# A change to a kernel

A Trainium2 kernel in raw Bass. Each change is traced through the code before it is run; then its result is given, and at the end why.

## The inputs

From the reference program:

~~~python
kernel_name = 'mk_decoder_preln_d1_seqx_r2_f0b5b6'
~~~

The reference program's inputs, by name, type and shape:

~~~text
x: float32 [2, 2048, 512]
ctx_1024: float32 [2, 77, 512]
L0_attn_W_q: float32 [512, 512]
L0_attn_W_k: float32 [512, 512]
L0_attn_W_v: float32 [512, 512]
L0_attn_W_o: float32 [512, 512]
L0_ffn_weights: float32 [512, 512]
L0_ffn_scale: float32 [512]
L0_ffn_bias: float32 [512]
~~~

## The kernel

This version passes the check below. Parts that the changes do not touch are left out, as marked.

~~~python
from contextlib import ExitStack
import numpy as np
import concourse.bass as bass
from concourse import mybir
F32 = mybir.dt.float32
F16 = mybir.dt.float16
ALU = mybir.AluOpType
ACT = mybir.ActivationFunctionType
AX_X = mybir.AxisListType.X
P = 128
B, S, D = 2, 2048, 512
H = 16
DK = D // H
T = 77
NTOK = B * S
CH = D // P
BLK = 512
TB = BLK // P
NBLK = NTOK // BLK
WS = 64.0
EPS = 1e-5
CLIP = 100.0
SM_SCALE = 1.0 / float(np.sqrt(np.float32(DK)))
KT = S // P
UQ = 1024
NU = B * H * S // UQ
# ... lines 27 to 35 stand in the diff
        return
    eng.wait_ge(sem, count)
def apart(eng, passed, *waits):
    for sem, c in waits:
        after(eng, sem, c)
    eng.sem_inc(passed)
def decoder_layer(nc, x, ctx_in, wq, wk, wv, wo, wf, fscale, fbias, ident_in, cos_in, sin_in, out):
    r_scr = nc.dram_tensor("r_scr", (2, UQ), F32, kind="Internal").ap()
    q_scr = nc.dram_tensor("q_scr", (B, 2, D, S), F16, kind="Internal").ap()
    k_scr = nc.dram_tensor("k_scr", (B, 2, D, S), F16, kind="Internal").ap()
    att_scr = nc.dram_tensor("att_scr", (B, D, S), F32, kind="Internal").ap()
    x_t = x.rearrange("b (n t p) d -> b n p t d", t=TB, p=P)
    x_s = x.rearrange("b (n t p) d -> b n p t d", t=TBLK // P, p=P)
    out_s = out.rearrange("b (n t p) d -> b n p t d", t=TBLK // P, p=P)
    with ExitStack() as top:
        def sb(name, shape, dt, st=top):
            return st.enter_context(nc.sbuf_tensor(name, shape, dt))
        def sem(name, st=top):
            return st.enter_context(nc.semaphore(name))
# ... lines 55 to 69 stand in the diff
        ctxr = sb("ctxr", [T, B, 2, D], F16)
# ... lines 71 to 128 stand in the diff
        self.fsc, self.fbi = fsc, fbi
        self.ctx_in, self.w_dram, self.fscale, self.fbias = ctx_in, (wo, wf), fscale, fbias
        self.sb, self.st = sb, st
        self.w_in = [sem(f"late_w_in{i}", st) for i in range(2)]
        self.c_in, self.sc_in = sem("c_in", st), sem("sc_in", st)
        self.signed = sem("signed", st)
        self.turned = sem("late_turned", st)
        self.hi_done, self.lo_done = sem("late_hi", st), sem("late_lo", st)
        self.c_hi = sem("c_hi", st)
        self.jobs = [("wo", c) for c in range(CH)] + [("ctx", b) for b in range(B)] + [("wf", c) for c in range(CH)]
        self.bank0, self.nbank = 0, 6
    def buffers(self, st):
        self.wraw = self.sb("late_wraw", [P, 2, CH, D], F32, st)
        self.craw = self.sb("craw", [T, B, D], F32, st)
    def bank(self, j):
        return self.bank0 + j % self.nbank
    def dst(self, j, half):
        m, c = self.jobs[j]
        if m == "wo":
            return self.wT["wo"][:, half, c, :]
        if m == "wf":
            return self.wfT[:, c, :]
        return self.ctxT[:, c, half, :, :]
    def src(self, j):
        bank = self.ps[:, self.bank(j), :]
        return bank.rearrange("p (c t) -> p c t", c=CH)[:, :, 0:T] if self.jobs[j][0] == "ctx" else bank
    def load(self, sp):
        for i, w in enumerate(self.w_dram):
            sp.dma_start(self.wraw[:, i, :, :], w.rearrange("(o p) i -> p o i", p=P)).then_inc(self.w_in[i], 16)
        sp.dma_start(self.craw[:, :, :], self.ctx_in.rearrange("b t d -> t b d")).then_inc(self.c_in, 16)
        for t, w in ((self.fsc, self.fscale), (self.fbi, self.fbias)):
            sp.dma_start(t[:, :], w.rearrange("(a d) -> a d", a=1).broadcast_to([P, D])).then_inc(self.sc_in, 16)
    def turn(self, pe):
        ps, ident = self.ps, self.ident
        for j, (m, c) in enumerate(self.jobs):
# ... lines 164 to 172 left out
            for o in range(CH):
                if m == "ctx":
                    ins = pe.transpose(ps[:, self.bank(j), o * P:o * P + T], self.craw[:, c, o * P:(o + 1) * P], ident[0:T, 0:T])
                else:
                    ins = pe.transpose(ps[:, self.bank(j), o * P:(o + 1) * P], self.wraw[:, 0 if m == "wo" else 1, o, c * P:(c + 1) * P],
                                       ident[:, :])
            ins.then_inc(self.turned, 1)
    def high(self, act):
        for j, (m, _) in enumerate(self.jobs):
            act.wait_ge(self.turned, j + 1)
            act.activation(self.dst(j, 0), self.src(j), ACT.Copy, scale=1.0 if m == "wf" else WS).then_inc(self.hi_done, 1)
    def early(self, act, dve):
        if act is not None:
            act.wait_ge(self.c_in, 16)
            for b in range(B):
                act.activation(self.ctxr[:, b, 0, :], self.craw[:, b, :], ACT.Copy, scale=WS).then_inc(self.c_hi, 1)
        if dve is not None:
            dve.wait_ge(self.w_in[1], 16)
            dve.tensor_scalar(self.wraw[:, 1, :, :], self.wraw[:, 1, :, :], 0.0, 0.5, ALU.is_ge, ALU.subtract).then_inc(self.signed, 1)
# ... lines 192 to 195 left out
            dve.tensor_scalar(self.fsc[:, :], self.fsc[:, :], 2.0, None, ALU.mult)
    def low(self, dve):
        for j, (m, _) in enumerate(self.jobs):
# ... lines 199 to 207 stand in the diff
        mv = sb("mv", [P, TB, 2], F32, st)
        var = sb("var", [P, TB], F32, st)
        std = sb("std", [P, TB], F32, st)
        rstd = sb("rstd", [P, TB], F32, st)
# ... lines 212 to 217 stand in the diff
        var_ok = sem("var_ok", st)
        std_ok = sem("std_ok", st)
        rstd_ok = sem("rstd_ok", st)
        normed = sem("normed", st)
        turned = sem("turned1", st)
# ... lines 223 to 231 left out
        stored = [sem(f"stored{i}", st) for i in range(2)]
        vps = sem("vps", st)
        v_ok = sem("v_ok", st)
        dve_passed = sem("dve_passed", st)
# ... lines 236 to 241 stand in the diff
            with eng.Fori(1, NBLK // 2) as i:
                for b in range(B):
                    body(i, b)
# ... lines 245 to 250 stand in the diff
                        g = NT * n + o
                        m, c0 = columns(o)
                        scr = (q_scr, k_scr)[m]
                        for half, ok in ((0, phi), (1, plo)):
                            sp.wait_ge(ok, g + 1)
                            sp.dma_start(scr[b, half, c0:c0 + P, bass.ds(i * BLK, BLK)],
                                         pair[:, o % 2, half, :]).then_inc(stored[o % 2], 16)
                def load(i, b):
                    n = 2 * i + b
                    sp.wait_ge(normed, TB * (n - 1))
                    sp.dma_start(xin[:, b, :, :], x_t[b, i]).then_inc(x_in[b], 16)
                with sp.Fori(0, NBLK // 2 - 1) as i:
# ... lines 263 to 275 stand in the diff
                def variance(i, b):
                    n = 2 * i + b
                    apart(dve, dve_passed, (stats, TB * (n + 1)))
                    for t in range(TB):
                        dve.bn_aggr(mv[:, t, :], stat[:, t, :]).then_inc(aggr, 1)
                    dve.wait_ge(aggr, TB * (n + 1))
# ... lines 282 to 286 left out
                def normalise(i, b, t):
# ... lines 288 to 290 left out
                    dve.tensor_scalar(xh[:, t, :], xin[:, b, t, :], mv[:, t, 0:1], rstd[:, t:t + 1],
                                      ALU.subtract, ALU.mult).then_inc(normed, 1)
# ... lines 293 to 298 left out
                def low(i, b):
                    n = 2 * i + b
# ... lines 301 to 307 stand in the diff
                            g, q = NT * n + o, NT // 2 * n + o // 2
                            dve.wait_ge(raw_ok, g + 1)
                            after(dve, phi, g - 3)
                            after(dve, plo, g - 3)
                            dve.tensor_tensor(prod[:, o // 2 % 2, EC, :], raw[:, o % 4, :], cos[:, bass.ds(i * BLK, BLK)],
                                              ALU.mult).then_inc(ec_ok, 1)
                        if 2 <= o < NT + 2:
# ... lines 315 to 320 left out
                            dve.tensor_tensor(prod[:, r // 2 % 2, into, :], prod[:, r // 2 % 2, into, :], prod[:, r // 2 % 2, other, :],
                                              ALU.add if e else ALU.subtract).then_inc(ro_ok, 1)
                        if o >= 3:
                            r = o - 3
                            dve.wait_ge(phi, NT * n + r + 1)
                            dve.tensor_tensor(pair[:, r % 2, 1, :], prod[:, r // 2 % 2, (EC, OC)[r % 2], :], pair[:, r % 2, 0, :],
                                              ALU.subtract).then_inc(plo, 1)
# ... lines 328 to 337 stand in the diff
                    rope(i - 1, 1, (i, 1))
                    low(i, 1)
                    rope(i, 0, None if last else (i + 1, 0))
# ... lines 341 to 347 stand in the diff
                    n = 2 * i + b
                    pe.wait_ge(normed, TB * (n + 1))
                    for c in range(CH):
                        g = CH * n + c
                        after(pe, xhi, g - 1)
                        after(pe, xlo, g - 1)
                        for t in range(TB):
                            ins = pe.transpose(ps[:, c % 2, t * P:(t + 1) * P], xh[:, t, c * P:(c + 1) * P], ident[:, :])
                        ins.then_inc(turned, 1)
                def three(dst, lhs, rhs):
                    k = 0
                    for c in range(CH):
                        for a, r in ((0, 0), (0, 1), (1, 0)):
# ... lines 361 to 390 stand in the diff
                    n = 2 * i + b
                    act.wait_ge(var_ok, n + 1)
                    act.activation(std[:, :], var[:, :], ACT.Sqrt).then_inc(std_ok, 1)
                def high(i, b):
                    n = 2 * i + b
                    after(act, vps, TB * (n - 1))
                    for c in range(CH):
                        act.wait_ge(turned, CH * n + c + 1)
                        act.activation(xT[:, b, 0, c, :], ps[:, c % 2, :], ACT.Copy).then_inc(xhi, 1)
                def split(g, o):
                    act.wait_ge(ro_ok, g + 1)
# ... lines 402 to 408 stand in the diff
                        act.wait_ge(proj, g + 1)
                        after(act, prod_ok, 3 * (NT // 2 * n + o // 2 - 1))
                        after(act, ec_ok, NT // 2 * n + o // 2 - 1)
                        act.activation(raw[:, o % 4, :], ps[:, 2 + o % 2, :], ACT.Copy, scale=1.0 / WS).then_inc(raw_ok, 1)
                        if o >= 2:
                            split(g - 2, o - 2)
                        if o == 6 and following:
                            root(*following)
# ... lines 417 to 429 stand in the diff
                    evacuate(i - 1, 1, (i, 1))
                    high(i, 1)
                    evacuate(i, 0, None if last else (i + 1, 0))
# ... lines 433 to 439 stand in the diff
                def body(i, b):
                    n = 2 * i + b
                    for o in range(0, NT, 2):
                        g, q = NT * n + o, NT // 2 * n + o // 2
                        even, odd = raw[:, o % 4, :], raw[:, o % 4 + 1, :]
                        apart(pool, pool_passed, (raw_ok, g + 1), (ro_ok, g - 2))
                        pool.tensor_tensor(prod[:, o // 2 % 2, ES, :], even, sin[:, bass.ds(i * BLK, BLK)], ALU.mult).then_inc(prod_ok, 1)
                        apart(pool, pool_passed, (raw_ok, g + 2), (phi, g - 2), (plo, g - 2))
# ... lines 448 to 491 stand in the diff
        d8_in = sem("d8_in", st)
        r8_ok = sem("r8_ok", st)
        r8_out = sem("r8_out", st)
        rb_in = sem("rb_in", st)
# ... lines 496 to 504 stand in the diff
            with eng.Fori(1, NHEAD // 2 - 1) as it:
                for s in range(ITER):
# ... lines 507 to 514 stand in the diff
        with nc.Block() as block:
            @block.gpsimd
            def _(pool):
                pool.memset(ones[:, :], 1.0).then_inc(init, 1)
                pool.wait_ge(init, 1)
                pool.memset(ks[MR:MR + 1, :, :], 1.0).then_inc(init, 1)
                pool.wait_ge(init, 2)
                def step(it, s):
                    k, u = s % KT, UNITS * it + s // KT
                    if k in POOL_TILES[1:]:
                        n = POOL_TILES.index(k)
                        pool.wait_ge(ex, ITER * it + s + 1)
# ... lines 527 to 530 left out
                        else:
                            after(pool, ps_p, NPA * u + n - 1)
                            first = acc
                        pool.tensor_tensor(acc, first, pr[:, s % NP, :], ALU.add).then_inc(ps_p, 1)
# ... lines 535 to 554 stand in the diff
                    sp.wait_ge(r8_ok, u + 1)
                    sp.dma_start(r_scr[p].rearrange("(p e) -> p e", p=P), r8[:, :]).then_inc(r8_out, 16)
                    sp.wait_ge(r8_out, 16 * (u + 1))
                    for j in range(4):
                        sp.dma_start(rb[j * DK:(j + 1) * DK, :],
                                     r_scr[p:p + 1, j * QB:(j + 1) * QB].broadcast_to([DK, QB])).then_inc(rb_in, 16)
                def store_att(b, i, w):
                    u = UNITS * (H // 2 * b + i) + w
                    par, uh = w // UH, w % UH
                    invert(u, w % 2)
                    sp.wait_ge(on_ok, u + 1)
                    for j in range(4):
# ... lines 567 to 592 stand in the diff
                        heads(b, i, False)
                    heads(b, H // 2 - 1, b == B - 1)
                sp.wait_ge(at_out, 64 * NU)
# ... lines 596 to 629 stand in the diff
                        ins = pe.matmul(ps[:, SC + 2 * (s % 2) + j, :], ks[:, par, k * P:(k + 1) * P], qs[:, par, q0:q0 + 512],
                                        start=True, stop=True)
                    ins.then_inc(sc, 1)
                def values(it, s):
                    g = ITER * it + s
                    par, k = head_of(s), s % KT
                    if s % HS == 0:
                        pe.wait_ge(v_copied, 2 * it + par + 1)
# ... lines 638 to 640 left out
                    for j in range(4):
                        ins = pe.matmul(ps[DK * j:DK * j + DK, OV, 0:QB], vh[:, par, k, :], pr[:, s % NP, j * QB:(j + 1) * QB],
                                        start=(k == 0), stop=(k == KT - 1), skip_group_check=True,
                                        tile_position=(0, DK * j))
                    if k not in POOL_TILES:
                        ins = row_sums(pr[:, s % NP, :])
                    ins.then_inc(pv, 1)
# ... lines 648 to 651 left out
                def row_sums(p):
                    for j in range(4):
                        ins = pe.matmul(ps[DK * j:DK * j + DK, OV, QB:2 * QB], ones[:, :], p[:, j * QB:(j + 1) * QB],
                                        start=False, stop=False, skip_group_check=True, tile_position=(0, DK * j))
                    return ins
# ... lines 657 to 675 stand in the diff
                def evacuate(u, p):
                    act.wait_ge(rs_all, u)
                    after(act, on_ok, u - 2)
                    act.activation(od[:, p, :], ps[:, OV, :], ACT.Copy).then_inc(od_ok, 1)
                def copy(it, par):
                    apart(act, passed, (pv, HS * (2 * it + par - 1)))
                    act.activation(vh[:, par, :, :], v_all[:, 2 * it + par, :, :], ACT.Copy).then_inc(v_copied, 1)
# ... lines 683 to 698 left out
                late.early(act, None)
                sweep(act, step)
                evacuate(NU, 1)
# ... lines 702 to 733 stand in the diff
                    after(dve, r8_out, 16 * (u - 1))
                    dve.reciprocal(r8[:, :], d8[:, :]).then_inc(r8_ok, 1)
                def normalise(it, w):
                    u = UNITS * it + w + 1
                    dve.wait_ge(rb_in, 64 * u)
# ... lines 739 to 755 stand in the diff
                late.low(dve)
                normalise(NHEAD // 2 - 1, 3)
def tail(nc, sb, sem, ps, wT, wfT, ctxT, ctxr, ident, fsc, fbi, x_s, att_scr, out_s):
    TT = TBLK // P
    NB = NTOK // TBLK
    G = 4
    HC = CH // 2
    with ExitStack() as st:
        xin = sb("xin3", [P, 2, TT, D], F32, st)
# ... lines 765 to 779 left out
        x_in = [sem(f"x_in3{p}", st) for p in range(2)]
# ... lines 781 to 783 left out
        turned = {g: sem(f"turned_{g}", st) for g in "BD"}
# ... lines 785 to 797 left out
        A_BANK, C_BANK, D_BANK, H_BANK = 6, 4, 4, 0
        T_BANK = {"D": 0, "B": 2}
        SPLITS = ((0, 0), (1, 0), (0, 1))
        class Slot:
            def __init__(self, k, r):
                self.k, self.r = k, r
# ... lines 804 to 817 left out
        with nc.Block() as block:
            @block.sync
            def _(sp):
                def load_attention(sl, off):
                    if blk := sl.block(off):
                        m, b, i, _ = blk
# ... lines 824 to 827 left out
                def load_x(sl, off):
                    if blk := sl.block(off):
                        m, b, i, _ = blk
# ... lines 831 to 837 left out
                def body(sl):
                    load_attention(sl, -2)
                    load_x(sl, -2)
                    store(sl)
# ... lines 842 to 887 left out
                        tiles("D", D_BANK, m, lambda t: [(xT2[:, a, c, t * P:(t + 1) * P], wfT[:, c, :])
                                                         for c in range(CH) for a in (0, 1)])
# ... lines 890 to 911 left out
                def high(g, sl, off, dst):
                    if not (blk := sl.block(off)):
                        return
                    for c in range(HC):
                        act.wait_ge(turned[g], HC * blk[0] + c + 1)
                        act.activation(dst[:, 0, 2 * c:2 * c + 2, :], ps[:, T_BANK[g] + c, :].rearrange("p (a t) -> p a t", a=2),
                                       ACT.Copy).then_inc(t_hi[g], 1)
# ... lines 919 to 940 left out
                def low(g, sl, off, dst):
                    if not (blk := sl.block(off)):
                        return
                    for c in range(HC):
                        dve.wait_ge(t_hi[g], HC * blk[0] + c + 1)
                        dve.tensor_tensor(dst[:, 1, 2 * c:2 * c + 2, :], ps[:, T_BANK[g] + c, :].rearrange("p (a t) -> p a t", a=2),
                                          dst[:, 0, 2 * c:2 * c + 2, :], ALU.subtract).then_inc(t_lo[g], 1)
# ... lines 948 to 986 left out
                            dve.wait_ge(tile["D"], TT * m + t + 1)
                            dve.tensor_tensor(y[:, b, t, :], ps[:, D_BANK + t, :], fsc[:, :], ALU.mult).then_inc(taken["D"], 1)
# ... lines 989 to 1000 left out
                def body(sl):
                    attention(sl, -1)
                    if blk := sl.block(3):
                        m, b, i, ring = blk
                        for t in range(TT):
                            n = TT * m + t
                            pool.wait_ge(taken["D"], n + 1)
                            pool.tensor_tensor(y[:, b, t, :], y[:, b, t, :], fbi[:, :], ALU.add).then_inc(biased, 1)
                            apart(pool, pool_passed, (biased, n + 1))
                            pool.tensor_scalar(y[:, b, t, :], y[:, b, t, :], CLIP, -CLIP, ALU.min, ALU.max).then_inc(clipped, 1)
                            pool.wait_ge(clipped, n + 1)
                            pool.tensor_tensor(y[:, b, t, :], y[:, b, t, :], xr[:, ring, t, :], ALU.add).then_inc(final, 1)
# ... lines 1013 to 1018 left out
    ident = np.eye(P, dtype=f)
# ... lines 1020 to 1038 left out
~~~

## The check

Each version is built for the chip and then run in the instruction-level simulator with its race detector on. The run must end, and the outputs must be finite and agree with the reference within bounds. A version can fail by a data race, a semaphore race, a deadlock, NaN or inf, wrong values, a read of memory that it has not written, or a refusal by the build. The simulator fills memory that was never written with NaN and refuses most reads of bytes that still belong to an earlier tile. The race detector takes semaphore waits and drains, with what follows from them, as order. Queue order serves between TensorE's matmuls and transposes, except in the row-tile case below; on another engine it does not order a compute instruction's write after an earlier compute instruction's read, whatever the distance. It also counts as data races, when nothing orders them, two engines on one PSUM bank and 32-partition quadrant, reads included; two matmuls from different row tiles of one tiling mode into one bank and quadrant; and two Pool instructions in which different Q7 cores both read or both write the same 16 partitions, the cores being counted from each operand's start partition. A wait on an engine's compute instruction covers its earlier compute instructions. Most reads of SBUF or PSUM bytes last written under another tensor's name are refused, padding included.

## Change 1, to the kernel above

~~~diff
--- before.py
+++ after.py
@@ -27,9 +27,15 @@
 NSTEP = NU * KT
 SR = 3 * DK
 MR = SR
-AHEAD = 22
+AHEAD = 24
 NP = 8
 POOL_TILES = (0, 1, 3, 4, 6, 7, 9, 10, 12, 13)
+UH = S // UQ
+QT = UQ // P
+KB = S // 512
+HS = UH * KT
+ITER = 2 * HS
+UNITS = ITER // KT
 TBLK = 256
 def after(eng, sem, count):
     if isinstance(count, int) and count <= 0:
@@ -55,15 +61,8 @@
         ps = top.enter_context(nc.psum_tensor("ps", [P, 8, 512], F32))
         ident = sb("ident", [P, P], F32)
         v_all = sb("v_all", [P, B * H, KT, DK], F32)
-        with ExitStack() as st:
-            wT = {m: sb(f"{m}T", [P, 2, CH, D], F16, st) for m in ("wq", "wk", "wv")}
-            cos = sb("cos", [P, S], F32, st)
-            sin = sb("sin", [P, S], F32, st)
-            xin = sb("xin", [P, 2, TB, D], F32, st)
-            tab_in = sem("tab_in", st)
-            x_in = [sem(f"x_in{i}", st) for i in range(2)]
-            weights(nc, sb, sem, ps, wT, ident, cos, sin, xin, tab_in, x_in, wq, wk, wv, x_t, ident_in, cos_in, sin_in)
-            project(nc, sb, sem, ps, wT, ident, v_all, cos, sin, xin, tab_in, x_in, x_t, q_scr, k_scr)
+        mxs = Maxima(sb, sem, ps, ident, q_scr, k_scr, top)
+        project(nc, sb, sem, ps, ident, v_all, mxs, x_t, (wq, wk, wv), ident_in, cos_in, sin_in, q_scr, k_scr)
         wT = {"wo": sb("woT", [P, 2, CH, D], F16)}
         wfT = sb("wfT", [P, CH, D], F16)
         ctxT = sb("ctxT", [P, B, 2, CH, T], F16)
@@ -71,58 +70,46 @@
         fsc = sb("fsc", [P, D], F32)
         fbi = sb("fbi", [P, D], F32)
         late = late_weights(sb, sem, ps, wT, wfT, ctxT, ctxr, ident, fsc, fbi, ctx_in, wo, wf, fscale, fbias, top)
-        attend(nc, sb, sem, ps, ident, v_all, q_scr, k_scr, r_scr, att_scr, late)
+        attend(nc, sb, sem, ps, v_all, mxs, r_scr, att_scr, late)
         tail(nc, sb, sem, ps, wT, wfT, ctxT, ctxr, ident, fsc, fbi, x_s, att_scr, out_s)
-def weights(nc, sb, sem, ps, wT, ident, cos, sin, xin, tab_in, x_in, wq, wk, wv, x_t, ident_in, cos_in, sin_in):
-    with ExitStack() as st:
-        wraw = sb("wraw", [P, 3, CH, D], F32, st)
-        w_in = [sem(f"w_in{i}", st) for i in range(3)]
-        id_in = sem("id_in", st)
-        turned = sem("turned", st)
-        hi_done = sem("hi_done", st)
-        lo_done = sem("lo_done", st)
-        NB = 8
-        mats = ("wq", "wk", "wv")
-        jobs = [(m, c) for m in range(3) for c in range(CH)]
-        def dst(j, half):
-            m, c = jobs[j]
-            return in_order(m, wT[mats[m]][:, half, c, :], "p (e r) -> p e r")
-        def src(j):
-            return in_order(jobs[j][0], ps[:, j % NB, :], "p (r e) -> p e r")
-        def in_order(m, a, pattern):
-            return a.rearrange(pattern, e=2) if m < 2 else a
-        with nc.Block() as block:
-            @block.sync
-            def _(sp):
-                sp.dma_start(ident[:, :], ident_in).then_inc(id_in, 16)
-                for i, w in enumerate((wq, wk, wv)):
-                    sp.dma_start(wraw[:, i, :, :], w.rearrange("(o p) i -> p o i", p=P)).then_inc(w_in[i], 16)
-                for b in range(B):
-                    sp.dma_start(xin[:, b, :, :], x_t[b, 0]).then_inc(x_in[b], 16)
-                sp.dma_start(cos[:, :], cos_in).then_inc(tab_in, 16)
-                sp.dma_start(sin[:, :], sin_in).then_inc(tab_in, 16)
-            @block.tensor
-            def _(pe):
-                pe.wait_ge(id_in, 16)
-                for j, (m, c) in enumerate(jobs):
-                    if c == 0:
-                        pe.wait_ge(w_in[m], 16)
-                    if j >= NB:
-                        pe.wait_ge(hi_done, j - NB + 1)
-                        pe.wait_ge(lo_done, j - NB + 1)
-                    for o in range(CH):
-                        ins = pe.transpose(ps[:, j % NB, o * P:(o + 1) * P], wraw[:, m, o, c * P:(c + 1) * P], ident[:, :])
-                    ins.then_inc(turned, 1)
-            @block.scalar
-            def _(act):
-                for j in range(len(jobs)):
-                    act.wait_ge(turned, j + 1)
-                    act.activation(dst(j, 0), src(j), ACT.Copy, scale=WS).then_inc(hi_done, 1)
-            @block.vector
-            def _(dve):
-                for j in range(len(jobs)):
-                    dve.wait_ge(hi_done, j + 1)
-                    dve.scalar_tensor_tensor(dst(j, 1), src(j), WS, dst(j, 0), ALU.mult, ALU.subtract).then_inc(lo_done, 1)
+class Weights:
+    BANKS = (2, 3, 4, 5, 6, 7)
+    def __init__(self, sb, sem, ps, ident, raw, dram, st):
+        self.T = [sb(f"w{m}T", [P, 2, CH, D], F16, st) for m in "qkv"]
+        self.ps, self.ident, self.raw, self.dram = ps, ident, raw, dram
+        self.w_in = [sem(f"w_in{i}", st) for i in range(3)]
+        self.turned = sem("w_turned", st)
+        self.hi_done = sem("w_hi", st)
+        self.lo_done = sem("w_lo", st)
+    def in_order(self, m, a, pattern):
+        return a.rearrange(pattern, e=2) if m < 2 else a
+    def dst(self, m, c, half):
+        return self.in_order(m, self.T[m][:, half, c, :], "p (e r) -> p e r")
+    def src(self, m, c):
+        return self.in_order(m, self.ps[:, self.bank(m, c), :], "p (r e) -> p e r")
+    def bank(self, m, c):
+        return self.BANKS[(CH * m + c) % len(self.BANKS)]
+    def load(self, sp, m):
+        sp.dma_start(self.raw[m], self.dram[m].rearrange("(o p) i -> p o i", p=P)).then_inc(self.w_in[m], 16)
+    def turn(self, pe, m):
+        pe.wait_ge(self.w_in[m], 16)
+        for c in range(CH):
+            j = CH * m + c
+            after(pe, self.hi_done, j - len(self.BANKS) + 1)
+            after(pe, self.lo_done, j - len(self.BANKS) + 1)
+            for o in range(CH):
+                ins = pe.transpose(self.ps[:, self.bank(m, c), o * P:(o + 1) * P], self.raw[m][:, o, c * P:(c + 1) * P],
+                                   self.ident[:, :])
+            ins.then_inc(self.turned, 1)
+    def high(self, act, m):
+        for c in range(CH):
+            act.wait_ge(self.turned, CH * m + c + 1)
+            act.activation(self.dst(m, c, 0), self.src(m, c), ACT.Copy, scale=WS).then_inc(self.hi_done, 1)
+    def low(self, dve, m):
+        for c in range(CH):
+            dve.wait_ge(self.hi_done, CH * m + c + 1)
+            dve.scalar_tensor_tensor(self.dst(m, c, 1), self.src(m, c), WS, self.dst(m, c, 0), ALU.mult, ALU.subtract)\
+                .then_inc(self.lo_done, 1)
 class late_weights:
     def __init__(self, sb, sem, ps, wT, wfT, ctxT, ctxr, ident, fsc, fbi, ctx_in, wo, wf, fscale, fbias, st):
         self.ps, self.wT, self.wfT, self.ctxT, self.ctxr, self.ident = ps, wT, wfT, ctxT, ctxr, ident
@@ -199,9 +186,12 @@
             if m != "wf":
                 dve.wait_ge(self.hi_done, j + 1)
                 dve.scalar_tensor_tensor(self.dst(j, 1), self.src(j), WS, self.dst(j, 0), ALU.mult, ALU.subtract).then_inc(self.lo_done, 1)
-def project(nc, sb, sem, ps, wT, ident, v_all, cos, sin, xin, tab_in, x_in, x_t, q_scr, k_scr):
+def project(nc, sb, sem, ps, ident, v_all, mxs, x_t, w_dram, ident_in, cos_in, sin_in, q_scr, k_scr):
     NT = 2 * CH
     with ExitStack() as st:
+        cos = sb("cos", [P, S], F32, st)
+        sin = sb("sin", [P, S], F32, st)
+        xin = sb("xin", [P, 2, TB, D], F32, st)
         xh = sb("xh", [P, TB, D], F32, st)
         xT = sb("xT", [P, 2, 2, CH, BLK], F16, st)
         stat = sb("stat", [P, TB, 6], F32, st)
@@ -212,6 +202,10 @@
         raw = sb("raw", [P, 4, BLK], F32, st)
         prod = sb("prod", [P, 2, 4, BLK], F32, st)
         EC, OS, OC, ES = range(4)
+        wt = Weights(sb, sem, ps, ident, (prod[:, 0, :, :], prod[:, 1, :, :], raw[:, :, :]), w_dram, st)
+        id_in = sem("id_in", st)
+        tab_in = sem("tab_in", st)
+        x_in = [sem(f"x_in{i}", st) for i in range(2)]
         pair = sb("pair", [P, 2, 2, BLK], F16, st)
         stats = sem("stats", st)
         aggr = sem("aggr", st)
@@ -236,6 +230,10 @@
         pool_passed = sem("pool_passed", st)
         def columns(o):
             return o // CH, (o % 2) * (D // 2) + (o % CH) // 2 * P
+        def v_bank(t, last):
+            return t % 2 if last else 6 + t % 2
+        def steps_beside(o):
+            return range(2 * (o - 1), 2 * o) if 1 <= o <= AHEAD // 2 else ()
         def loop(eng, body):
             for b in range(B):
                 body(0, b)
@@ -245,6 +243,14 @@
         with nc.Block() as block:
             @block.sync
             def _(sp):
+                sp.dma_start(ident[:, :], ident_in).then_inc(id_in, 16)
+                wt.load(sp, 0)
+                sp.dma_start(xin[:, 0, :, :], x_t[0, 0]).then_inc(x_in[0], 16)
+                wt.load(sp, 1)
+                sp.dma_start(xin[:, 1, :, :], x_t[1, 0]).then_inc(x_in[1], 16)
+                wt.load(sp, 2)
+                sp.dma_start(cos[:, :], cos_in).then_inc(tab_in, 16)
+                sp.dma_start(sin[:, :], sin_in).then_inc(tab_in, 16)
                 def body(i, b):
                     n = 2 * i + b
                     for o in range(NT):
@@ -263,13 +269,18 @@
                     for b in range(B):
                         load(i + 1, b)
                         body(i, b)
-                for b in range(B):
-                    body(NBLK // 2 - 1, b)
+                body(NBLK // 2 - 1, 0)
+                for o in range(2):
+                    sp.wait_ge(stored[o], 16 * NT * (NBLK - 1))
+                mxs.load(sp, 0, 0, 0)
+                mxs.load(sp, 0, 0, 1)
+                body(NBLK // 2 - 1, 1)
+                mxs.store_max(sp, (0, 0))
+                sp.wait_ge(mxs.m_in[0], 16)
                 for o in range(2):
                     sp.wait_ge(stored[o], 16 * NT * NBLK)
             @block.vector
             def _(dve):
-                dve.wait_ge(tab_in, 32)
                 def statistics(i, b, t):
                     dve.wait_ge(x_in[b], 16 * (i + 1))
                     dve.bn_stats(stat[:, t, :], xin[:, b, t, :]).then_inc(stats, 1)
@@ -301,7 +312,7 @@
                     for c in range(CH):
                         dve.wait_ge(xhi, CH * n + c + 1)
                         dve.tensor_tensor(xT[:, b, 1, c, :], ps[:, c % 2, :], xT[:, b, 0, c, :], ALU.subtract).then_inc(xlo, 1)
-                def rope(i, b, following):
+                def rope(i, b, following, beside=None):
                     n = 2 * i + b
                     for o in range(NT + 3):
                         if o % 2 == 0 and o < NT:
@@ -328,10 +339,20 @@
                         if following:
                             for do in norm_steps[o]:
                                 do(*following)
+                        if beside:
+                            beside(o)
+                def first_maxima(o):
+                    for s in steps_beside(o):
+                        mxs.reduce(dve, 0, s)
+                        mxs.negate(dve, 0, s)
+                wt.low(dve, 0)
                 norm(0, 0)
                 low(0, 0)
+                wt.low(dve, 1)
                 norm(0, 1)
                 low(0, 1)
+                wt.low(dve, 2)
+                dve.wait_ge(tab_in, 32)
                 rope(0, 0, (1, 0))
                 def two(i, last):
                     low(i, 0)
@@ -341,7 +362,9 @@
                 with dve.Fori(1, NBLK // 2 - 1) as i:
                     two(i, False)
                 two(NBLK // 2 - 1, True)
-                rope(NBLK // 2 - 1, 1, None)
+                rope(NBLK // 2 - 1, 1, None, first_maxima)
+                for o in range(NT + 3, NT + TB + 1):
+                    first_maxima(o)
             @block.tensor
             def _(pe):
                 def turn(i, b):
@@ -361,30 +384,46 @@
                             ins = pe.matmul(dst, lhs(a, c), rhs(r, c), start=(k == 0), stop=(k == 3 * CH - 1))
                             k += 1
                     return ins
-                def multiply(i, b):
+                def multiply(i, b, beside=None):
                     n = 2 * i + b
                     pe.wait_ge(xlo, CH * (n + 1))
                     for o in range(NT):
                         g = NT * n + o
                         m, c0 = columns(o)
-                        w = wT[("wq", "wk")[m]]
+                        w = wt.T[m]
                         after(pe, raw_ok, g - 1)
                         three(ps[:, 2 + o % 2, :], lambda a, c: w[:, a, c, c0:c0 + P],
                               lambda r, c: xT[:, b, r, c, :]).then_inc(proj, 1)
+                        if beside:
+                            beside(o)
                     for t in range(TB):
                         g = TB * n + t
                         after(pe, v_ok, g - 1)
-                        three(ps[:, 6 + t % 2, :], lambda a, c: xT[:, b, a, c, t * P:(t + 1) * P],
-                              lambda r, c: wT["wv"][:, r, c, :]).then_inc(vps, 1)
+                        three(ps[:, v_bank(t, beside), :], lambda a, c: xT[:, b, a, c, t * P:(t + 1) * P],
+                              lambda r, c: wt.T[2][:, r, c, :]).then_inc(vps, 1)
+                        if beside:
+                            beside(NT + t)
+                def first_maxima(o):
+                    for s in steps_beside(o):
+                        for j in range(2):
+                            mxs.scores(pe, 0, s, j)
+                        mxs.turn_max(pe, 0, s)
+                pe.wait_ge(id_in, 16)
+                wt.turn(pe, 0)
                 turn(0, 0)
+                wt.turn(pe, 1)
                 turn(0, 1)
+                wt.turn(pe, 2)
+                pe.wait_ge(wt.hi_done, 3 * CH)
+                pe.wait_ge(wt.lo_done, 3 * CH)
                 multiply(0, 0)
                 with pe.Fori(1, NBLK // 2) as i:
                     turn(i, 0)
                     multiply(i - 1, 1)
                     turn(i, 1)
                     multiply(i, 0)
-                multiply(NBLK // 2 - 1, 1)
+                multiply(NBLK // 2 - 1, 1, first_maxima)
+                first_maxima(NT + TB)
             @block.scalar
             def _(act):
                 def root(i, b):
@@ -402,7 +441,7 @@
                     if not (isinstance(g, int) and g < 2):
                         act.wait_ge(stored[o % 2], 16 * (g - o % 2))
                     act.activation(pair[:, o % 2, 0, :], prod[:, o // 2 % 2, (EC, OC)[o % 2], :], ACT.Copy).then_inc(phi, 1)
-                def evacuate(i, b, following):
+                def evacuate(i, b, following, last=False):
                     n = 2 * i + b
                     for o in range(NT):
                         g = NT * n + o
@@ -417,13 +456,16 @@
                     for t in range(TB):
                         act.wait_ge(vps, TB * n + t + 1)
                         act.activation(v_all[:, b * H:(b + 1) * H, i * TB + t, :],
-                                       ps[:, 6 + t % 2, :].rearrange("p (h d) -> p h d", h=H), ACT.Copy, scale=1.0 / WS).then_inc(v_ok, 1)
+                                       ps[:, v_bank(t, last), :].rearrange("p (h d) -> p h d", h=H), ACT.Copy, scale=1.0 / WS).then_inc(v_ok, 1)
                         if t < 2:
                             split(NT * (n + 1) - 2 + t, NT - 2 + t)
+                wt.high(act, 0)
                 root(0, 0)
                 high(0, 0)
+                wt.high(act, 1)
                 root(0, 1)
                 high(0, 1)
+                wt.high(act, 2)
                 evacuate(0, 0, (1, 0))
                 def two(i, last):
                     high(i, 0)
@@ -433,7 +475,7 @@
                 with act.Fori(1, NBLK // 2 - 1) as i:
                     two(i, False)
                 two(NBLK // 2 - 1, True)
-                evacuate(NBLK // 2 - 1, 1, None)
+                evacuate(NBLK // 2 - 1, 1, None, True)
             @block.gpsimd
             def _(pool):
                 pool.wait_ge(tab_in, 32)
@@ -448,44 +490,117 @@
                         pool.tensor_tensor(prod[:, o // 2 % 2, OS, :], odd, sin[:, bass.ds(i * BLK, BLK)], ALU.mult).then_inc(prod_ok, 1)
                         pool.tensor_tensor(prod[:, o // 2 % 2, OC, :], odd, cos[:, bass.ds(i * BLK, BLK)], ALU.mult).then_inc(prod_ok, 1)
                 loop(pool, body)
-def attend(nc, sb, sem, ps, ident, v_all, q_scr, k_scr, r_scr, att_scr, late):
-    UH = S // UQ
-    QT = UQ // P
-    KB = S // 512
-    HS = UH * KT
+def head_of(s):
+    return (s // HS) % 2
+def exists(it, s):
+    return not (isinstance(it, int) and ITER * it + s >= NSTEP)
+class Maxima:
+    BANKS = (4, 5, 7)
+    TURN_AT = 4
+    def __init__(self, sb, sem, ps, ident, q_scr, k_scr, st):
+        self.ps, self.ident, self.q_scr, self.k_scr = ps, ident, q_scr, k_scr
+        self.qs = sb("qs", [MR + 1, 2, S], F16, st)
+        self.ks = sb("ks", [MR + 1, 2, S], F16, st)
+        self.rmax = sb("rmax", [P, QT, KB], F32, st)
+        self.m8 = sb("m8", [P, QT], F32, st)
+        self.mrow = sb("mrow", [QT, P], F16, st)
+        self.qk_in = [sem(f"qk_in{i}", st) for i in range(2)]
+        self.mx = sem("mx", st)
+        self.md = sem("md", st)
+        self.m_all = sem("m_all", st)
+        self.m_t = sem("m_t", st)
+        self.m_r = sem("m_r", st)
+        self.m_in = [sem(f"m_in{i}", st) for i in range(2)]
+    def bank(self, i):
+        return self.BANKS[(i + (i >= self.TURN_AT)) % 3]
+    def load(self, sp, b, i, par):
+        EH = DK // 2
+        for scr, stack, halves in ((self.q_scr, self.qs, (0, 1, 0)), (self.k_scr, self.ks, (0, 0, 1))):
+            for r, half in enumerate(halves):
+                for e in range(2):
+                    r0 = r * DK + e * EH
+                    sp.dma_start(stack[r0:r0 + EH, par, :], scr[b, half, bass.ds(e * (D // 2) + (2 * i + par) * EH, EH), :])\
+                        .then_inc(self.qk_in[par], 16)
+    def store_max(self, sp, v):
+        it, w = v
+        u = 4 * it + w
+        par, uh = w // UH, w % UH
+        sp.wait_ge(self.m_r, u + 1)
+        sp.dma_start(self.qs[MR:MR + 1, par, uh * UQ:(uh + 1) * UQ], self.mrow[:, :]).then_inc(self.m_in[par], 16)
+    def scores(self, pe, it, s, j):
+        if not exists(it, s):
+            return
+        par, uh, k = head_of(s), (s // KT) % UH, s % KT
+        if s % HS == 0 and j == 0:
+            pe.wait_ge(self.qk_in[par], 192 * (it + 1 + (0 if s < ITER else 1)))
+        idx = 2 * k + j
+        qt, kb = idx // KB, idx % KB
+        u = UNITS * it + s // KT
+        if idx == self.TURN_AT + 2:
+            after(pe, self.m_r, u)
+        if idx in (self.TURN_AT, self.TURN_AT + 1):
+            after(pe, self.md, 2 * KT * u + idx - 1)
+        else:
+            after(pe, self.md, 2 * KT * u + idx - 2)
+        q0 = uh * UQ + qt * P
+        pe.matmul(self.ps[:, self.bank(idx), :], self.qs[0:SR, par, q0:q0 + P], self.ks[0:SR, par, kb * 512:(kb + 1) * 512],
+                  start=True, stop=True).then_inc(self.mx, 1)
+    def turn_max(self, pe, it, s):
+        if s % KT != self.TURN_AT // 2 - 1:
+            return
+        v = 4 * it + s // KT
+        if isinstance(v, int) and (v == 0 or v > NU):
+            return
+        pe.wait_ge(self.m_all, v)
+        after(pe, self.md, 2 * KT * v + (self.TURN_AT - 2 if exists(it, s) else 0))
+        pe.transpose(self.ps[0:QT, self.BANKS[self.TURN_AT % 3], 0:P], self.m8[:, :], self.ident[:, :]).then_inc(self.m_t, 1)
+    def reduce(self, dve, it, s):
+        if not exists(it, s):
+            return
+        a = ITER * it + s
+        u = 4 * it + s // KT
+        if s % KT == 0:
+            after(dve, self.m_all, u)
+        for j in range(2):
+            idx = 2 * (s % KT) + j
+            dve.wait_ge(self.mx, 2 * a + j + 1)
+            dve.tensor_reduce(self.rmax[:, idx // KB, idx % KB:idx % KB + 1], self.ps[:, self.bank(idx), :], AX_X, ALU.max).then_inc(self.md, 1)
+        if s % KT == KT - 1:
+            dve.wait_ge(self.md, 2 * a + 2)
+            after(dve, self.m_t, u)
+            dve.tensor_reduce(self.m8[:, :], self.rmax[:, :, :], AX_X, ALU.max).then_inc(self.m_all, 1)
+    def negate(self, dve, it, s):
+        if s % KT != self.TURN_AT // 2 - 1:
+            return
+        v = 4 * it + s // KT
+        if isinstance(v, int) and (v == 0 or v > NU):
+            return
+        dve.wait_ge(self.m_t, v)
+        q = s // KT - 2
+        if q >= 0:
+            dve.wait_ge(self.m_in[q // UH], 16 * (UH * it + q % UH + 1))
+        dve.tensor_scalar(self.mrow[:, :], self.ps[0:QT, self.BANKS[self.TURN_AT % 3], 0:P], -1.0, None, ALU.mult).then_inc(self.m_r, 1)
+def attend(nc, sb, sem, ps, v_all, mxs, r_scr, att_scr, late):
     QB = UQ // 4
     NPA = len(POOL_TILES) - 1
-    ITER = 2 * HS
     NHEAD = B * H
-    UNITS = ITER // KT
+    qs, ks = mxs.qs, mxs.ks
     with ExitStack() as st:
         late.buffers(st)
-        qs = sb("qs", [MR + 1, 2, S], F16, st)
-        ks = sb("ks", [MR + 1, 2, S], F16, st)
         vh = sb("vh", [P, 2, KT, DK], F32, st)
         ones = sb("ones", [P, DK], F32, st)
         psum_p = sb("psum_p", [P, 2, UQ], F32, st)
         pr = sb("pr", [P, NP, UQ], F32, st)
-        rmax = sb("rmax", [P, QT, KB], F32, st)
-        m8 = sb("m8", [P, QT], F32, st)
-        mrow = sb("mrow", [QT, P], F16, st)
         od = sb("od", [P, 2, 2 * QB], F32, st)
         d8 = sb("d8", [P, UQ // P], F32, st)
         r8 = sb("r8", [P, UQ // P], F32, st)
         rb = sb("rb", [P, QB], F32, st)
         on = sb("on", [P, QB], F32, st)
-        qk_in = [sem(f"qk_in{i}", st) for i in range(2)]
         init = sem("init", st)
         v_copied = sem("v_copied", st)
         sc = sem("sc", st)
         ex = sem("ex", st)
         pv = sem("pv", st)
-        mx = sem("mx", st)
-        md = sem("md", st)
-        m_all = sem("m_all", st)
-        m_t = sem("m_t", st)
-        m_r = sem("m_r", st)
-        m_in = [sem(f"m_in{i}", st) for i in range(2)]
         ps_p = sem("ps_p", st)
         rs_all = sem("rs_all", st)
         od_ok = sem("od_ok", st)
@@ -496,9 +611,7 @@
         on_ok = sem("on_ok", st)
         at_out = sem("at_out", st)
         passed = sem("passed", st)
-        SC, MX, OV, MISC = 0, 4, 6, 7
-        def head_of(s):
-            return (s // HS) % 2
+        SC, OV = 0, 6
         def sweep(eng, step):
             for s in range(ITER):
                 step(0, s)
@@ -507,8 +620,6 @@
                     step(it, s)
             for s in range(ITER):
                 step(NHEAD // 2 - 1, s)
-        def exists(it, s):
-            return not (isinstance(it, int) and ITER * it + s >= NSTEP)
         def adds(tiles, it, s):
             upto = sum(1 for k in tiles if k <= s % KT)
             return (len(tiles) - 1) * (UNITS * it + s // KT) + (max(1, upto - 1) if upto else 0)
@@ -535,20 +646,6 @@
                 sweep(pool, step)
             @block.sync
             def _(sp):
-                def load(b, i, par):
-                    EH = DK // 2
-                    for scr, stack, halves in ((q_scr, qs, (0, 1, 0)), (k_scr, ks, (0, 0, 1))):
-                        for r, half in enumerate(halves):
-                            for e in range(2):
-                                r0 = r * DK + e * EH
-                                sp.dma_start(stack[r0:r0 + EH, par, :], scr[b, half, bass.ds(e * (D // 2) + (2 * i + par) * EH, EH), :])\
-                                    .then_inc(qk_in[par], 16)
-                def store_max(v):
-                    it, w = v
-                    u = 4 * it + w
-                    par, uh = w // UH, w % UH
-                    sp.wait_ge(m_r, u + 1)
-                    sp.dma_start(qs[MR:MR + 1, par, uh * UQ:(uh + 1) * UQ], mrow[:, :]).then_inc(m_in[par], 16)
                 def invert(u, p):
                     sp.wait_ge(od_ok, u + 1)
                     sp.dma_start(d8[:, :], od[0:P:DK, p, QB:2 * QB]).then_inc(d8_in, 16)
@@ -567,26 +664,23 @@
                         q0 = uh * UQ + j * QB
                         sp.dma_start(att_scr[b, bass.ds((2 * i + par) * DK, DK), q0:q0 + QB],
                                      on[j * DK:(j + 1) * DK, :]).then_inc(at_out, 16)
-                load(0, 0, 0)
-                load(0, 0, 1)
-                store_max((0, 0))
                 late.load(sp)
                 def heads(b, i, last):
                     base = H // 2 * b + i
                     nb, ni = (b + 1, 0) if isinstance(i, int) and i + 1 == H // 2 else (b, i + 1)
-                    store_max((base, 1))
+                    mxs.store_max(sp, (base, 1))
                     store_att(b, i, 0)
-                    store_max((base, 2))
+                    mxs.store_max(sp, (base, 2))
                     if not last:
                         sp.wait_ge(sc, ITER * base + HS)
-                        load(nb, ni, 0)
+                        mxs.load(sp, nb, ni, 0)
                     store_att(b, i, 1)
-                    store_max((base, 3))
+                    mxs.store_max(sp, (base, 3))
                     store_att(b, i, 2)
                     if not last:
-                        store_max((base + 1, 0))
+                        mxs.store_max(sp, (base + 1, 0))
                         sp.wait_ge(sc, ITER * base + 2 * HS)
-                        load(nb, ni, 1)
+                        mxs.load(sp, nb, ni, 1)
                     store_att(b, i, 3)
                 for b in range(B):
                     with sp.Fori(0, H // 2 - 1) as i:
@@ -596,34 +690,11 @@
             @block.tensor
             def _(pe):
                 pe.wait_ge(init, 2)
-                def maxima(it, s):
-                    if not exists(it, s):
-                        return
-                    a = ITER * it + s
-                    par, uh, k = head_of(s), (s // KT) % UH, s % KT
-                    if s % HS == 0:
-                        pe.wait_ge(qk_in[par], 192 * (it + 1 + (0 if s < ITER else 1)))
-                    for j in range(2):
-                        idx = 2 * k + j
-                        qt, kb = idx // KB, idx % KB
-                        after(pe, md, 2 * a + j - 1)
-                        q0 = uh * UQ + qt * P
-                        pe.matmul(ps[:, MX + j, :], qs[0:SR, par, q0:q0 + P], ks[0:SR, par, kb * 512:(kb + 1) * 512],
-                                  start=True, stop=True).then_inc(mx, 1)
-                def turn_max(it, s):
-                    if s % KT != 1:
-                        return
-                    v = 4 * it + s // KT
-                    if isinstance(v, int) and (v == 0 or v > NU):
-                        return
-                    pe.wait_ge(m_all, v)
-                    after(pe, m_r, v - 1)
-                    pe.transpose(ps[0:QT, MISC, 0:P], m8[:, :], ident[:, :]).then_inc(m_t, 1)
                 def scores(it, s):
                     g = ITER * it + s
                     par, uh, k = head_of(s), (s // KT) % UH, s % KT
                     if k == 0:
-                        pe.wait_ge(m_in[par], 16 * (UH * it + uh + 1))
+                        pe.wait_ge(mxs.m_in[par], 16 * (UH * it + uh + 1))
                     after(pe, ex, g - 1)
                     for j in range(2):
                         q0 = uh * UQ + j * 512
@@ -657,19 +728,17 @@
                 def step(it, s):
                     scores(it, s)
                     sa = s + AHEAD
-                    maxima(it, sa)
-                    turn_max(it, sa)
+                    mxs.scores(pe, it, sa, 0)
                     if s >= 1:
                         values(it, s - 1)
                     elif not (isinstance(it, int) and it == 0):
                         values(it - 1, ITER - 1)
-                for s in range(AHEAD):
-                    maxima(0, s)
-                    turn_max(0, s)
+                    mxs.scores(pe, it, sa, 1)
+                    mxs.turn_max(pe, it, sa)
                 sweep(pe, step)
                 values(NHEAD // 2 - 1, ITER - 1)
                 pe.wait_ge(ex, NSTEP)
-                pe.wait_ge(md, 2 * NSTEP)
+                pe.wait_ge(mxs.md, 2 * NSTEP)
                 late.turn(pe)
             @block.scalar
             def _(act):
@@ -702,32 +771,6 @@
                 late.high(act)
             @block.vector
             def _(dve):
-                def maxima(it, s):
-                    if not exists(it, s):
-                        return
-                    a = ITER * it + s
-                    u = 4 * it + s // KT
-                    if s % KT == 0:
-                        after(dve, m_all, u)
-                    for j in range(2):
-                        idx = 2 * (s % KT) + j
-                        dve.wait_ge(mx, 2 * a + j + 1)
-                        dve.tensor_reduce(rmax[:, idx // KB, idx % KB:idx % KB + 1], ps[:, MX + j, :], AX_X, ALU.max).then_inc(md, 1)
-                    if s % KT == KT - 1:
-                        dve.wait_ge(md, 2 * a + 2)
-                        after(dve, m_t, u)
-                        dve.tensor_reduce(m8[:, :], rmax[:, :, :], AX_X, ALU.max).then_inc(m_all, 1)
-                def negate(it, s):
-                    if s % KT != 2:
-                        return
-                    v = 4 * it + s // KT
-                    if isinstance(v, int) and (v == 0 or v > NU):
-                        return
-                    dve.wait_ge(m_t, v)
-                    q = s // KT - 2
-                    if q >= 0:
-                        dve.wait_ge(m_in[q // UH], 16 * (UH * it + q % UH + 1))
-                    dve.tensor_scalar(mrow[:, :], ps[0:QT, MISC, 0:P], -1.0, None, ALU.mult).then_inc(m_r, 1)
                 def invert(it, w):
                     u = UNITS * it + w + 1
                     dve.wait_ge(d8_in, 16 * u)
@@ -739,17 +782,14 @@
                     after(dve, at_out, 64 * (u - 1))
                     dve.tensor_tensor(on[:, :], od[:, w % 2, 0:QB], rb[:, :], ALU.mult).then_inc(on_ok, 1)
                 def step(it, s):
-                    maxima(it, s + AHEAD)
-                    negate(it, s + AHEAD)
+                    mxs.reduce(dve, it, s + AHEAD)
+                    mxs.negate(dve, it, s + AHEAD)
                     for at, do in ((5, invert), (9, normalise)):
                         if s % KT == at:
                             if s >= KT:
                                 do(it, s // KT - 1)
                             elif not (isinstance(it, int) and it == 0):
                                 do(it - 1, UNITS - 1)
-                for s in range(AHEAD):
-                    maxima(0, s)
-                    negate(0, s)
                 late.early(None, dve)
                 sweep(dve, step)
                 invert(NHEAD // 2 - 1, 3)
~~~

### Trace

1. Hunks in order.
   - Constants: AHEAD goes from 22 to 24. UH=2, QT=8, KB=4, HS=32, ITER=64, UNITS=4 become global.
   - Top level: `Maxima` (qs, ks, rmax, m8, mrow and its semaphores) lives in `top`. `weights` disappears as a block.
   - `Weights`: PSUM banks 2..7, raw data in prod[:,0], prod[:,1] and raw, semaphores w_in, w_turned, w_hi, w_lo.
   - `project`: allocates cos, sin, xin. SP issues the first loads, and the first q/k stack loads between blocks n=6 and n=7. DVE, PE and ACT interleave the weight jobs. The last block moves V to banks 0,1 and runs 24 maxima steps beside it.
   - `Maxima`: banks 4,5,7, with the transpose in bank 5.
   - `attend`: loses its prologue, uses mxs, splits scores j=0/1 around values, OV=6.

2. Space in `project`. Top holds 512 + 65536 + 16384 + 416 = 82848 bytes. The larger project tensors are cos and sin 16384, xin 16384, xh 8192, xT 16384, raw 8192, prod 16384, weights 24576, pair 4096, together 110592. The sum is near 193.5 KB against about 212,800, so it fits. `attend` comes to about 178 KB. The tail tensors are partly left out, so no total can be formed there.

3. Do the weight jobs collide in PSUM? Jobs 0..11 take banks 2,3,4,5 / 6,7,2,3 / 4,5,6,7. Job 6 reuses bank 2 after hi_done ≥ 1 and lo_done ≥ 1, and job 11 reuses bank 7 after 6 of each. Token transposes use banks 0,1. `multiply(0, 0)` comes after `pe.wait_ge(wt.hi_done, 3 * CH)` and the same on lo_done, so banks 2,3,6,7 and the weights are ready.

4. Who overwrites the raw weights in prod and raw? ACT writes raw after `act.wait_ge(proj, g + 1)`, and that PE matmul follows all `wt.turn` calls. DVE and Pool write prod after raw_ok, which follows from it. DVE reads cos only after its moved `dve.wait_ge(tab_in, 32)`, and Pool keeps its own wait.

5. Does the prologue interleaving cycle? PE goes turn w0, turn x0, turn w1, turn x1, turn w2. ACT goes high w0, root, high x0, high w1, root, high x1, high w2. DVE goes low w0, norm, low x0, low w1, norm, low x1, low w2. Each consumer's producer comes earlier in the matching order; job 6 needs only job 0. No cycle is found in the printed lines.

6. Is the scratch complete when the stacks load? Each block adds 8 stores of 16 to each stored[o], that is 16*NT = 128. After `body(NBLK // 2 - 1, 0)`, seven blocks are issued and SP waits 16*8*7. Batch 0 consists of n=0,2,4,6, so heads 0 and 1 of batch 0 are whole. Each load gives 12 DMAs, 192 on qk_in[par], matching PE's first wait.

7. Maxima banks within a unit: idx 0→4, 1→5, 2→7, 3→4, then 4→7, 5→4, 6→5, 7→7, 8→4, and so on to 31→7.
   - idx 3 needs idx 0 reduced (md 32u+1) and waits 32u+1.
   - idx 4 needs idx 2 (32u+3) and waits that. idx 5 needs idx 3 (32u+4) and waits that.
   - idx 6 follows the transpose in bank 5 and waits m_r ≥ u.
   - idx 0,1,2 of the next unit need idx 29,30,31 of the last, which are 32u-2, 32u-1 and 32u; the waits are the same.
   - The transpose waits md 32v+2, which covers idx 1.
   So the rotation itself is sound. For u=0, though, idx 0, 1 and 2 have no md wait at all, since `after` returns for counts ≤ 0. Their first entry into banks 4,5,7 must be guarded by something else.

8. First entry, banks 4 and 5. Their last users are weight jobs 8 and 9 (and before them 2 and 3), covered by the hi_done/lo_done waits of 12.

9. First entry, bank 7. Its last user before n=7 is the V product of n=6, t=3: `v_bank(t, beside)` gives 6 + 3%2 = 7. ACT reads it with `ps[:, v_bank(t, last), :]` and signals v_ok = 28. Which wait puts that read before idx 2?
   - In `multiply(3, 1, first_maxima)`, n=7. At o=0, g=56, the wait is raw_ok ≥ 55. At o=1, g=57, it is raw_ok ≥ 56.
   - raw_ok 56 belongs to n=6, o=7. In `evacuate` the raw loop precedes the V loop, so it says nothing about V of n=6.
   - `steps_beside(1)` is range(0,2): step 0 writes banks 4 and 5, and step 1 with j=0 is idx 2, writing bank 7. raw_ok ≥ 57, which would cover the V loop, is waited on only at o=2.

10. Can another chain cover it? Beside the raw_ok waits, every PE wait between that V product and idx 2 is taken in turn.
   - `pe.wait_ge(xlo, CH * (n + 1))` with 32 needs ACT's high(3,1). In ACT's `two` that comes before evacuate(3,0), so it precedes the read.
   - `pe.wait_ge(self.qk_in[par], 192)`: SP issues these loads after stored covers n=6, which needs phi = 56 and plo = 56. phi 56 is split(55,7), issued in the V loop at t=1, straight after the t=1 evacuation. ACT's evacuations for t=2 and t=3 are later in its queue. plo 56 on DVE needs only phi 56 and product semaphores.
   - The V matmul for t=3 of n=6 waits v_ok ≥ 26, and v_ok ≥ 28 first appears at n=7, t=1, after beside(8).
   None reaches v_ok 28 or a later ACT instruction.

11. What of idx 3 and later? idx 3 waits md ≥ 1. DVE makes that in rope n=7 at o=1, after o=0's `dve.wait_ge(raw_ok, g + 1)` = 57, an ACT instruction behind the V evacuations. Hence only idx 2 escapes. Its matmul writes all 128 partitions of bank 7 (M=128), and ACT's copy reads all 128, so the same bank and quadrants are touched. The stores and loads in between take microseconds, so real overlap is unlikely, but elapsed time is not order, and the PSUM page of the Trainium skill asks for a semaphore guard by bank × quadrant.

12. V of n=7 in banks 0,1: these held token transposes, and the xlo 32 wait covers both readers. t=2 waits v_ok ≥ 29, which is t=0. Clean.

13. Deadlock in n=7: DVE's beside(k) waits for scores that PE issues after proj k or V. DVE o=9 and o=10 need phi from V t=0 and t=1, issued before beside(9). negate(17) needs the transpose at step 17, which needs m_all 1 and md 34, both earlier on DVE. `store_max` on SP comes after body(3,1). It ends.

14. `attend`: negate at sa=33 has q=0 and waits m_in[0] ≥ 16, already met. store_max((0,1)) waits m_r ≥ 2. sa=65 at it=15 gives v=64, which is allowed, and sa=81 gives 65, which returns. Banks 0..3, 4/5/7 and 6 are disjoint. The late bank 5 is behind the last m_in wait, which carries m_r 64.

15. Weighing: numbers, counts and progress agree. One pair lacks order on every schedule: PE's idx 2 write to bank 7 in `first_maxima(1)`, and ACT's read of V n=6, t=3. The forecast is that the detector reports it as a data race on PSUM, before any wrong value would show.

Verdict before the run: it fails with a data race (chance of passing: 6 in 100).

### Result

The version failed with a data race.

~~~text
PsumBankConflict: PSUM bank conflict (core 0): PE WRITE(ps) and the earlier Activation READ(ps) both use PSUM bank 7, partitions 0-31, and nothing orders them: the earlier instruction is Activation instruction #192 and engine PE is only synchronized with Activation instructions through #190.
Prior Instruction I-2766 : ACT Activation wait:S[vps]>=28 out=[dt.float32@v_all_set+480:[[16384, 128], [512, 16], [1, 32]]] in=[dt.float32@ps_set+3584:[[4096, 128], [1, 512]], 0, 0.015625, 0] func=ActivationFunctionType.Copy  update:S[v_ok]++1
Current Instruction I-1925 :  PE Matmult out=[dt.float32@ps_set+3584:[[4096, 128], [1, 512]]] in=[dt.float16@ks_set+1024:[[4096, 96], [1, 512]], dt.float16@qs_set:[[4096, 96], [1, 128]]] start_tensor_calc=True stop_tensor_calc=True tile_size=(128, 128) tile_position=(0, 0)  update:S[mx]++1
~~~

## Trying a fix

Steps 9 and 10 found this fault: instruction #192 is the copy behind `vps` 28, #190 the phi-56 split, and the `mx` matmul is idx 2. The repair tried here supplies `v_ok` 28 before bank 7's first score; `first_maxima(1)` is its latest shared place.

~~~diff
--- before.py
+++ after.py
@@ -405,4 +405,6 @@
                             beside(NT + t)
                 def first_maxima(o):
+                    if o == 1:
+                        pe.wait_ge(v_ok, TB * (NBLK - 1))
                     for s in steps_beside(o):
                         for j in range(2):
~~~

The wait is for 4 * 7 = 28, exactly the copy of n=6, t=3, and every later score follows it on PE. That copy needs only work PE has already issued, so no cycle arises; increment 29 needs a V product issued after the wait, so the semaphore stays ordered. No space is added. Banks 4 and 5, and the V products in banks 0 and 1, have their own guards. What remains is a second fault hidden in `attend` or in lines left out. Chance of passing: 85 in 100.

The patched version passed the check.

The run confirms that a PE wait for `v_ok` 28 ahead of the first maxima step removes the conflict, and no second fault showed; the patched version was not run on a chip. The patch cures the fault. It orders more than the fault needs: idx 0 and idx 1, in banks 4 and 5, now also follow the last V copy of n=6, though only idx 2 needed that. A wait directly before idx 2 would be narrower; that was not run.

## Why change 1 failed

The deciding rule comes from the check: two engines on one PSUM bank and quadrant need an order. The PSUM page of the Trainium skill states the same hazard. Before the change the score matmuls of the maxima ran in `attend`, a later block, in banks 4 and 5, while the V products used 6 and 7 in `project`.

On a chip an overlap would raise `PSUM_COLLISION` and could spoil V. The DMA round trip and two 12-matmul groups in between make it unlikely; not run.

The trace in hindsight. Steps 9 and 10 decided it, and the message confirms both ends: the PE output and the ACT input both stand at `ps_set+3584`, which is 7·512, the PE operand `ks_set+1024` is kb 2, and the ACT copy waits for `vps` 28, which is n=6, t=3. The repair's wait stands before every score, so its pass does not test step 11's claim that only idx 2 escapes; that rests on the printed waits.

Step 5 rested partly on left-out lines, and step 2 left the tail total open; the patched version was built and its run ended, which settles both.

To carry over. When work from a later phase is moved beside an earlier loop, list for each PSUM bank and quadrant the last accesses of the old use by other engines, reads included, and find what orders them before the first new access. Counts passed to `after` that fall to 0 or below in the first trip give no wait at all.
